# A change to a kernel

A Trainium2 kernel in Tile. Each change is traced through the code before it is run; then its result is given, and at the end why.

## The inputs

From the reference program:

~~~python
kernel_name = 'mk_gnn_preln_d1_gnn_r8_bad59f'
def setup_inputs(seed: int=0):
    np.random.seed(seed)
    _w = jnp.asarray
    def _rec_inputs():
        import jax
        import jax.numpy as jnp
        _gk = jax.random.key(seed)
        x = -0.0003713 + 1 * jax.random.normal(jax.random.fold_in(_gk, 1), (12500, 256), jnp.float32)
        src = jax.random.randint(jax.random.fold_in(_gk, 2), (200000,), 0, 12500, jnp.int32)
        dst = jnp.minimum((12500 * jax.random.uniform(jax.random.fold_in(_gk, 3), (200000,)) ** 2.0).astype(jnp.int32), 99999)
        _o = jnp.argsort(dst, stable=True)
        src = src[_o]
        dst = dst[_o]
        return (x, src, dst)
    x, src, dst = _rec_inputs()
    def _L0_gnn_setup():
        import jax, jax.numpy as jnp
        import numpy as np
        N, HID, HEADS = (6250, 256, 8)
        D = HID // HEADS
        E = 100000
        def _gnn_layer(x, edge_index, Wq, bq, Wk, bk, Wv, bv, Wskip, bskip, gamma, beta):
            n = x.shape[0]
            src, dst = (edge_index[0], edge_index[1])
            q = (x @ Wq + bq).reshape(n, HEADS, D)
            k = (x @ Wk + bk).reshape(n, HEADS, D)
            v = (x @ Wv + bv).reshape(n, HEADS, D)
            logits = jnp.einsum('ehd,ehd->eh', q[dst], k[src]) / jnp.sqrt(jnp.float32(D))
            seg_max = jax.ops.segment_max(logits, dst, num_segments=n)
            expv = jnp.exp(logits - seg_max[dst])
            denom = jax.ops.segment_sum(expv, dst, num_segments=n)
            attn = expv / denom[dst]
            agg = jax.ops.segment_sum(attn[:, :, None] * v[src], dst, num_segments=n)
            out = agg.reshape(n, HID) + (x @ Wskip + bskip)
            h = jax.nn.gelu(out, approximate=False)
            y = x + h
            mu = jnp.mean(y, axis=-1, keepdims=True)
            var = jnp.var(y, axis=-1, keepdims=True)
            return (y - mu) / jnp.sqrt(var + 1e-05) * gamma + beta
        key = jax.random.key(seed)
        ks = jax.random.split(key, 12)
        s = 0.02
        x = jax.random.normal(ks[0], (N, HID), dtype=jnp.float32)
        edge_index = jax.random.randint(ks[1], (2, E), 0, N, dtype=jnp.int64)
        Wq = jax.random.normal(ks[2], (HID, HID), dtype=jnp.float32) * s
        bq = jnp.zeros((HID,), dtype=jnp.float32)
        Wk = jax.random.normal(ks[3], (HID, HID), dtype=jnp.float32) * s
        bk = jnp.zeros((HID,), dtype=jnp.float32)
        Wv = jax.random.normal(ks[4], (HID, HID), dtype=jnp.float32) * s
        bv = jnp.zeros((HID,), dtype=jnp.float32)
        Wskip = jax.random.normal(ks[5], (HID, HID), dtype=jnp.float32) * s
        bskip = jnp.zeros((HID,), dtype=jnp.float32)
        gamma = jnp.ones((HID,), dtype=jnp.float32)
        beta = jnp.zeros((HID,), dtype=jnp.float32)
        return {'x': x, 'edge_index': edge_index, 'Wq': Wq, 'bq': bq, 'Wk': Wk, 'bk': bk, 'Wv': Wv, 'bv': bv, 'Wskip': Wskip, 'bskip': bskip, 'gamma': gamma, 'beta': beta}
    _L0_gnn_all = _L0_gnn_setup()
    _L0_gnn_in = {k: v for k, v in _L0_gnn_all.items() if k in ('Wq', 'bq', 'Wk', 'bk', 'Wv', 'bv', 'Wskip', 'bskip', 'gamma', 'beta')}
    del _L0_gnn_all
    return {'x': x, 'src': src, 'dst': dst, 'L0_gnn_Wq': _L0_gnn_in['Wq'], 'L0_gnn_bq': _L0_gnn_in['bq'], 'L0_gnn_Wk': _L0_gnn_in['Wk'], 'L0_gnn_bk': _L0_gnn_in['bk'], 'L0_gnn_Wv': _L0_gnn_in['Wv'], 'L0_gnn_bv': _L0_gnn_in['bv'], 'L0_gnn_Wskip': _L0_gnn_in['Wskip'], 'L0_gnn_bskip': _L0_gnn_in['bskip'], 'L0_gnn_gamma': _L0_gnn_in['gamma'], 'L0_gnn_beta': _L0_gnn_in['beta']}
~~~

## The kernel

This version passes the check below. Parts that the changes do not touch are left out, as marked.

~~~python
import bisect
import math
from contextlib import ExitStack
import concourse.bass as bass
import concourse.tile as tile
from concourse import mybir
from concourse._compat import with_exitstack
from concourse.bass import ds
from concourse.masks import make_identity
F32 = mybir.dt.float32
BF16 = mybir.dt.bfloat16
I32 = mybir.dt.int32
AF = mybir.ActivationFunctionType
OP = mybir.AluOpType
AX = mybir.AxisListType
# ... lines 16 to 21 left out
P = 128
HEADS = 8
# ... lines 24 to 26 left out
S = 8
K = 3
CH = K * P
# ... lines 30 to 32 left out
USED = {WNN: 30, WN: 60}
# ... lines 34 to 39 left out
ROOM = 128
# ... lines 41 to 43 left out
def gnn_kernel(ctx: ExitStack, tc: tile.TileContext, x, src, dst, Wq, bq, Wk, bk, Wv, bv,
               Wskip, bskip, gamma, beta, out):
    nc = tc.nc
    N, HID = x.shape
    E = src.shape[0]
# ... lines 49 to 56 left out
    dram = ctx.enter_context(tc.tile_pool(name="dram", bufs=1, space=DRAM))
# ... lines 58 to 60 left out
    ident = consts.tile([P, P], F32, name="ident")
# ... lines 62 to 68 left out
    gam = consts.tile([P, HID], F32, name="gam")
# ... lines 70 to 75 left out
        return nc.scalar.dma_start(t, bass.AP(tensor=a.tensor, offset=a.offset,
                                              ap=[[0, t.shape[0]], [1, HID]]))
    def pieces(b3, b, scale):
        with tc.tile_pool(name="pcs", bufs=1) as pool:
            left = pool.tile([3, 3, HID], F32, name="left")
# ... lines 81 to 105 left out
        ps = psum.tile([P, KC, P], F32, name="ps_t")
# ... lines 107 to 112 left out
        st = pool.tile([P, n, 6], F32, name="st")
# ... lines 114 to 120 left out
    def project(plan, check):
# ... lines 122 to 140 left out
        with tc.tile_pool(name="proj_c", bufs=1) as cpool, \
                tc.tile_pool(name="proj", bufs=2) as pool, \
                tc.tile_pool(name="proj_ps", bufs=2, space=PSUM) as psum:
# ... lines 144 to 159 left out
            def measure(i):
                g = group[i]
                b, n = i - starts[g], sizes[g]
                if b == 0:
                    st = pool.tile([P, 4, 6], F32, name="st", bufs=3)
                    mv = pool.tile([P, 4, 2], F32, name="mv", bufs=4)[:, :n, :]
                    nr = pool.tile([P, 4, 2], F32, name="nr", bufs=4)[:, :n, :]
                    sd = pool.tile([P, 4], F32, name="sd", bufs=3)[:, :n]
                    at[g] = st, mv, nr, sd
                nc.vector.bn_stats(at[g][0][:, b, :], x_in[g][:, b, :])
# ... lines 170 to 173 left out
            def spread(g):
                nc.scalar.activation(at[g][3], at[g][1][:, :, 1], AF.Sqrt, bias=eps)
# ... lines 176 to 193 left out
            def turn(i):
                ps = psum.tile([P, KC, P], F32, name="ps_t")
                h = h_of[group[i]][:, i - starts[group[i]], :]
                for c in range(KC):
                    nc.tensor.transpose(ps[:, c, :], h[:, c * P:(c + 1) * P], ident)
                hT = pool.tile([P, KC, P], F32, name="hT", bufs=4)
                nc.scalar.copy(hT, ps)
                return hT
# ... lines 202 to 218 left out
            rooted, waiting, full, ends = [], [], [], [a + n for a, n in zip(starts, sizes)]
            filler, rest = aside(zero, biases), 0
            def stats(g):
                nonlocal measured, summed, counted
                for j in range(starts[g], ends[g]):
                    measure(j)
                for j in range(starts[g], ends[g]):
                    gather_up(j)
                measured = summed = ends[g]
                counted = g + 1
# ... lines 229 to 250 left out
            for i in range(NBLK):
# ... lines 252 to 312 left out
                if rest == 0:
                    rest = next(plan, NBLK)
# ... lines 315 to 319 left out
    def queries(q_tab):
        with tc.tile_pool(name="qry", bufs=2) as pool, \
                tc.tile_pool(name="qry_ps", bufs=2, space=PSUM) as psum:
            for b in range(NBLK):
                h = pool.tile([P, HID], F32, name="h_q")
                nc.sync.dma_start(h, h_tab[b * P:(b + 1) * P, :])
                hT, _ = transposed(pool, psum, h)
# ... lines 327 to 334 left out
    def finish(pool, psum, n, xt, sums, weights, h, b_s, bet, o):
# ... lines 336 to 341 left out
        for b in range(n):
            hT, _ = transposed(pool, psum, h[:, b, :])
# ... lines 344 to 353 left out
        nc.vector.scalar_tensor_tensor(nm, mean, -1.0, rstd, op0=OP.mult, op1=OP.mult)
        for b in range(n):
            nc.scalar.activation(o[:, b, :], o[:, b, :], AF.Identity, scale=rstd[:, b:b + 1],
                                 bias=nm[:, b:b + 1])
        nc.vector.tensor_mul(o, o, gam[:, None, :].to_broadcast([P, n, HID]))
        nc.gpsimd.tensor_add(xt, xt, bet[:, None, :].to_broadcast([P, n, HID]))
        nc.vector.tensor_add(o, o, xt)
# ... lines 361 to 369 stand in the diff
    pl = ctx.enter_context(tc.tile_pool(name="plan", bufs=1))
    flag = pl.tile([1, 3], I32, name="flag")
    idx = pl.tile([P, S, K, NST], I32, name="idx")
    d0_row = pl.tile([1, NST * S], I32, name="d0_row")
    slot_row = pl.tile([1, NSLOT // 2, 4], I32, name="slot_row")
    near = pl.tile([6 * S, S * WN], BF16, name="near")
    near_n = pl.tile([6 * S, 4 * WNN + 4 * WN], BF16, name="near_n")
    e_tab = dram.tile([NST, 6 * S, CH], BF16, name="e_tab")
    pen_tab = dram.tile([NST, 2, S, CH + 1], F32, name="pen_tab")
# ... lines 379 to 385 stand in the diff
    with tc.If(fits > 0) as branch:
        table = dram.tile([S, NT, SUMS], F32, name="table")
        walk_streams(tc, N, HID, NST, KL, many, ident, idx, d0_row, slot_row, near, near_n, e_tab, pen_tab,
                     h_tab, kv_tab, table, x, out, w_q, w_s, one_row, b_q3, b_s3, b_o3,
                     gam, eps)
    with branch.Else():
        gtab = dram.tile([NP + P, SUMS + HEADS], F32, name="gtab")
# ... lines 393 to 395 left out
        with tc.tile_pool(name="gfin", bufs=2) as pool, \
                tc.tile_pool(name="gfin_c", bufs=1) as cpool, \
                tc.tile_pool(name="gfin_ps", bufs=2, space=PSUM) as psum:
# ... lines 399 to 402 left out
            for b0 in range(0, NBLK, NB):
                xt = pool.tile([P, NB, HID], F32, name="x_f")
                sums = pool.tile([P, NB, SUMS], F32, name="sums")
# ... lines 406 to 428 left out
    return bass.AP(tensor=a.tensor, offset=a.offset + first + n - 1, ap=[a.ap[0], [-1, n]])
def fetch_edges(nc, t, a, E, C):
    full, rest = divmod(E, C)
# ... lines 432 to 436 left out
def load_edges(nc, pool, a, E, C, fill, name):
    t = pool.tile([P, C], I32, name=name)
    nc.gpsimd.memset(t, fill)
    fetch_edges(nc, t, a, E, C)
    return t
def load_next(nc, pool, dst, E, C, N):
    nxt = pool.tile([P, 1], I32, name="nxt_i")
    nc.vector.memset(nxt, N)
    starts = E // C if E % C else E // C - 1
# ... lines 446 to 457 stand in the diff
    worst = pool.tile([P, 2], F32, name="worst")
    nc.vector.memset(worst, 0.0)
    zero = ep.tile([1, 1], I32, name="zero_i")
    nc.vector.memset(zero, 0)
    edges = []
    for fill, name in ((N, "edges_i"), (0, "edges_s")):
        edges.append(ep.tile([P, C], I32, name=name))
        nc.gpsimd.memset(edges[-1], fill)
    dst_i, src_i = edges
# ... lines 467 to 473 stand in the diff
                   allow_small_or_imprecise_dtypes=True)
# ... lines 475 to 484 stand in the diff
    nxt_i = load_next(nc, ep, dst, E, C, N)
    fetch_edges(nc, src_i, src, E, C)
    for t in (dst_p, src_p):
        nc.gpsimd.dma_start(t[0:1, :], zero)
    d = ep.tile([P, C + 1], F32, name="chk_d")
    def check():
        nc.scalar.copy(d[:, C:], nxt_i)
# ... lines 492 to 495 left out
        for _ in range(3):
            yield 1
        nc.vector.tensor_reduce(worst[:, 0:1], d[:, :C], AX.X, OP.max)
        for _ in range(3):
            yield 1
    def plan():
        M = slot_row.shape[1] * 2
        due = pool.tile([1, M], I32, name="due")
        nc.gpsimd.iota(due, pattern=[[1, M // 2], [0, 2]], base=0, channel_multiplier=0)
        pad = pool.tile([NST, 1], F32, name="pad")
        nc.gpsimd.memset(pad, PAD)
        for t, a in ((dst_p, dst_i), (src_p, src_i)):
            nc.gpsimd.dma_start(t[1:, 0].rearrange("(p c) -> p c", c=C), a)
# ... lines 509 to 529 stand in the diff
        nc.vector.tensor_copy(at_i, at)
        yield 1
# ... lines 532 to 537 stand in the diff
        def limits(s):
            nc.scalar.activation(past[:, s, :], slot, AF.Relu, scale=-128.0, bias=lim[:, s:s + 1])
        for i in range(2 * S):
            t, tab = ((dch, dst_p), (sch, src_p))[i // S]
            nc.gpsimd.indirect_dma_start(
                out=t[:, i % S, :], out_offset=None, in_=tab[:, :],
                in_offset=bass.IndirectOffsetOnAxis(ap=at_i[:, i % S:i % S + 1], axis=0))
# ... lines 545 to 550 stand in the diff
        d0 = pool.tile([NST, S], F32, name="d0")
        nc.vector.tensor_copy(d0, dch[:, :, 0])
        nc.vector.tensor_copy(d0[0:1, 1:], dch[0:1, 1:, 1])
        nc.vector.memset(d0[0:1, 0:1], 0.0)
        nc.vector.tensor_tensor(d0, d0, last, op=OP.min)
# ... lines 556 to 559 left out
        turn = pool.tile([NST, S], F32, name="turn")
        nc.vector.tensor_copy(turn, dch[:, :, CH - 1])
        nc.vector.tensor_tensor(turn, turn, last, op=OP.min)
# ... lines 563 to 575 left out
        nc.gpsimd.dma_start(d0_row, bass.AP(tensor=d0_d.tensor, offset=d0_d.offset,
                                          ap=[[0, 1], [1, NST * S]]))
# ... lines 578 to 583 left out
        def each(t, a, function, scale, bias):
            for s in range(S):
                nc.scalar.activation(t[:, s], a[:, s], function, scale=scale, bias=bias)
                yield 1
        def row(r):
            return pool.tile([NST, S, CH], BF16, name="row5", bufs=3)
        def stored(r, t):
            nc.gpsimd.dma_start(e_tab[:, r * S:(r + 1) * S, :], t)
# ... lines 592 to 622 left out
        behind = tables()
# ... lines 624 to 638 left out
        line = pool.tile([1, 2, S], F32, name="line")
# ... lines 640 to 644 left out
        bad = pool.tile([1, 3, S], F32, name="bad")
        nc.vector.tensor_sub(bad[:, 0], nn[:, 1:], line[:, 1, :])
        for i, w in enumerate((WNN, WN)):
            nc.vector.tensor_scalar(bad[:, 0, i * 4:i * 4 + 4], bad[:, 0, i * 4:i * 4 + 4],
                                    float(USED[w]), None, op0=OP.is_gt)
        cnt = pool.tile([1, 1, S], F32, name="cnt")
# ... lines 651 to 657 stand in the diff
        done, more_b = done[:, 0], done[:, 1]
        done3 = done.rearrange("o (t s) -> o t s", s=S)
        lead_i = pool.tile([1, S], I32, name="lead_i")
        lead = pool.tile([1, S], F32, name="lead")
        nc.vector.tensor_scalar(lead, cnt[:, 0], float(P - 1), None, op0=OP.add)
# ... lines 663 to 673 left out
        nc.vector.tensor_scalar(full, done, float(P), None, op0=OP.is_ge)
# ... lines 675 to 699 left out
        wide = pool.tile([P, 3, F], F32, name="wide")
        nc.gpsimd.dma_start(wide, bass.AP(tensor=gvu_d.tensor, offset=gvu_d.offset,
                                        ap=[[0, P], [F, 3], [1, F]]))
        num = pool.tile([P, F], F32, name="num")
        nc.gpsimd.iota(num, pattern=[[1, F]], base=0, channel_multiplier=0,
                       allow_small_or_imprecise_dtypes=True)
        k = pool.tile([P, 8], F32, name="k")
        nc.gpsimd.iota(k[:, 0:1], pattern=[[0, 1]], base=0, channel_multiplier=1,
                       allow_small_or_imprecise_dtypes=True)
# ... lines 709 to 734 left out
        ps = psum.tile([1, 3, P], F32, name="ps_w")
# ... lines 736 to 748 left out
        ps = psum.tile([2, P], F32, name="ps_w")
# ... lines 750 to 766 left out
        for _ in behind:
            yield 1
    return plan(), check()
def make_near(tc, near, near_n):
    nc = tc.nc
    wide = S * WN
    with tc.tile_pool(name="near", bufs=1) as pool:
        def iota(t, pattern, base=0):
            nc.gpsimd.iota(t, pattern=pattern, base=base, channel_multiplier=0,
                           allow_small_or_imprecise_dtypes=True)
        pi = pool.tile([6 * S, 2], I32, name="near_p")
        nc.gpsimd.iota(pi, pattern=[[0, 2]], base=0, channel_multiplier=1)
# ... lines 779 to 787 left out
        for out, cols in ((near, wide), (near_n, near_n.shape[1])):
# ... lines 789 to 828 left out
            if cols < wide:
                ends = pool.tile([6 * S, 1], F32, name="near_e")
# ... lines 831 to 836 left out
def walk_streams(tc, N, HID, NST, KL, many, ident, idx, d0_row, slot_row, near, near_n, e_tab, pen_tab, h_tab,
                 kv_tab, table, x, out, w_q, w_s, one_row, b_q3, b_s3, b_o3, gam, eps):
    nc = tc.nc
    KV = kv_tab.shape[1]
    SUMS = HID + HEADS
    D = HID // HEADS
    SH = S * HEADS
    KC = HID // P
    NT = table.shape[1]
# ... lines 846 to 848 left out
    def keep(ins):
        before = latest.get(ins.ins.engine)
        if before is not None:
            tc.add_manual_dep(ins.ins, before, mybir.DependencyInfo(
                mybir.DependencyClass.NoSync, mybir.DependencyReason.DATA), reason="kept order")
        latest[ins.ins.engine] = ins.ins.name
        return ins
# ... lines 856 to 859 left out
    class Pair:
# ... lines 861 to 863 left out
        def places(self):
            self.sums = self.pool.tile([P, 2, SUMS], F32, name="sums")
# ... lines 866 to 871 left out
        def fetch(self):
            self.places()
            nodes = loaded(slot_row[0:1, self.m, 0:2], N - P)
            rows = loaded(slot_row[0:1, self.m, 2:4], S * NT - P)
            for b, (node, row) in enumerate(zip(nodes, rows)):
                self.keep(nc.sync.dma_start(self.sums[:, b, :], tab[ds(row, P), :]))
                self.keep(nc.sync.dma_start(self.x[:, b, :], x[ds(node, P), :]))
                self.keep(nc.sync.dma_start(self.h[:, b, :], h_tab[ds(node, P), :]))
        def divisors(self):
            self.den = self.pool.tile([P, 2, HEADS], F32, name="den")
            self.keep(nc.vector.tensor_scalar(self.den, self.sums[:, :, :HEADS], 1e-30, None,
                                              op0=OP.max))
            self.keep(nc.vector.reciprocal(self.den, self.den))
        def turn(self):
            ps = self.ps_h()
            for b in range(2):
                for c in range(KC):
                    self.keep(nc.tensor.transpose(ps[:, b, c, :], self.h[:, b, c * P:(c + 1) * P],
                                                  ident))
            self.hT = self.pool.tile([P, 2, KC, P], F32, name="hT")
            self.keep(nc.scalar.copy(self.hT, ps))
        def divide(self):
            self.keep(nc.vector.tensor_mul(
                self.o.rearrange("p b (h d) -> p b h d", h=HEADS),
                self.sums[:, :, HEADS:].rearrange("p b (h d) -> p b h d", h=HEADS),
                self.den[:, :, :, None].to_broadcast([P, 2, HEADS, D])))
        def skip(self):
            self.ps = self.ps_o()
            self.keep(nc.tensor.matmul(self.ps, one_row, b_s3, start=True, stop=False,
                                       skip_group_check=True))
            for b in range(2):
                for c in range(KC):
                    self.keep(nc.tensor.matmul(self.ps[:, b, :], self.hT[:, b, c, :], w_s[:, c, :],
                                               start=False, stop=False, skip_group_check=True))
        def add(self):
            for b in range(2):
                self.keep(nc.tensor.matmul(self.ps[:, b, :], ident, self.o[:, b, :], start=False,
                                           stop=True, skip_group_check=True))
        def gelu(self):
# ... lines 911 to 920 stand in the diff
            self.rstd = self.pool.tile([P, 2], F32, name="rstd" + self.own, bufs=self.depth)
            self.keep(nc.scalar.activation(self.rstd, self.mv[:, :, 1], AF.Sqrt, bias=eps))
        def factors(self):
            self.nm = self.pool.tile([P, 2], F32, name="nm" + self.own, bufs=self.depth)
            self.keep(nc.vector.reciprocal(self.rstd, self.rstd))
            self.keep(nc.vector.scalar_tensor_tensor(self.nm, self.mv[:, :, 0], -1.0, self.rstd,
                                                     op0=OP.mult, op1=OP.mult))
        def normal(self):
            for b in range(2):
                self.keep(nc.scalar.activation(self.g[:, b, :], self.g[:, b, :], AF.Identity,
                                               scale=self.rstd[:, b:b + 1],
                                               bias=self.nm[:, b:b + 1]))
        def shifted(self):
            self.xb = hot_ps.tile([P, 2, HID], F32, name="ps_hot")
            self.keep(nc.tensor.matmul(self.xb, one_row, b_o3, start=True, stop=False,
                                       skip_group_check=True))
            for b in range(2):
                self.keep(nc.tensor.matmul(self.xb[:, b, :], ident, self.x[:, b, :], start=False,
                                           stop=True, skip_group_check=True))
        def scale(self):
            self.keep(nc.vector.tensor_mul(self.g, self.g,
                                           gam[:, None, :].to_broadcast([P, 2, HID])))
            self.keep(nc.vector.tensor_add(self.y, self.g, self.xb))
        def store(self, b):
            if b == 0 and not self.own:
                self.nodes = loaded(slot_row[0:1, self.m, 0:2], N - P)
            ins = self.keep(nc.sync.dma_start(out[ds(self.nodes[b], P), :], self.y[:, b, :]))
            tc.declare_no_dep(ins.ins, group="stores", reason="a node's row is the same in every block")
            tc.add_to_no_dep_group("stores", ins.ins)
    class Last(Pair):
# ... lines 951 to 954 left out
        def places(self):
# ... lines 956 to 960 left out
            self.o = self.g = self.sums[:, :, HEADS:]
            self.y = self.x
        def fetch_rows(self):
            self.places()
            self.nodes = loaded(slot_row[0:1, self.m, 0:2], N - P)
# ... lines 966 to 971 stand in the diff
            for b, row in enumerate(self.rows):
                self.keep(nc.sync.dma_start(self.sums[:, b, :], tab[ds(row, P), :]))
    rest = []
    with ExitStack() as es:
        def pool_of(name, bufs, **kw):
            return es.enter_context(tc.tile_pool(name=name, bufs=bufs, **kw))
# ... lines 978 to 985 left out
        hot_ps = pool_of("hot_ps", 2, space=PSUM)
# ... lines 987 to 997 left out
        def nodes(c):
# ... lines 999 to 1001 left out
        def table_of(function):
            keep(nc.scalar.activation(dummy[:, 1:2], dummy[:, 0:1], function))
        def tiles_of(c):
            return KL if c == NST - 1 else K
        step = [dict() for _ in range(NST + 3)]
        def where(s):
            return (0, NARROW[s], WNN) if s in NARROW else (s // 2 - 1, s % 2 * WN, WN)
# ... lines 1009 to 1018 left out
        def windows(c):
            hw = step[c]["hw"] = hold.tile([P, 3, HID], F32, name="hw")
            for s, node in enumerate(nodes(c)):
                i, at, w = where(s)
# ... lines 1023 to 1026 left out
            ps = hot_ps.tile([P, 2, KC, P], F32, name="ps_hot")[:, :len(tiles)]
# ... lines 1028 to 1040 left out
            ps = hot_ps.tile([P, 2, HID], F32, name="ps_hot")[:, :n]
# ... lines 1042 to 1049 left out
        def gather(c, j, behind=None):
            t = gath.tile([P, S, KV], F32, name="kv")
            for s in range(S):
# ... lines 1053 to 1055 left out
                if s == 0 and behind:
                    tc.add_manual_dep(ins.ins, behind, mybir.DependencyInfo(
# ... lines 1058 to 1060 left out
        waiting = []
        def gather_row(t, c, j, s, behind):
# ... lines 1063 to 1065 left out
            tc.add_manual_dep(ins.ins, behind, mybir.DependencyInfo(
                mybir.DependencyClass.Sync, mybir.DependencyReason.DATA),
                reason="turn of the gathers")
        def turns(behind, n=1):
            for _ in range(n):
                if waiting:
                    gather_row(*waiting.pop(0), behind)
        def gather_next(c, j):
            if c + 2 < NST and j < tiles_of(c + 2):
                t = gath.tile([P, S, KV], F32, name="kv")
                step[c + 2].setdefault("kv", []).append(t)
                waiting.extend((t, c + 2, j, s) for s in range(S))
# ... lines 1078 to 1081 left out
            ps = hot_ps.tile([P, S * WN], F32, name="ps_hot")
# ... lines 1083 to 1087 left out
        def hot_n(c, j):
            n = near_n.shape[1]
            if j == 0:
                step[c]["to_n"] = hot.tile([P, K, n], F32, name="to_n", bufs=1)
            ps = hot_ps.tile([P, S * WN], F32, name="ps_hot")[:, :n]
            keep(nc.tensor.matmul(ps, step[c]["et"][:, j * P:(j + 1) * P], near_n, start=True,
                                  stop=True))
            turns(latest[PE])
            keep(nc.scalar.activation(step[c]["to_n"][:, j, :], ps, AF.Relu, scale=-1.0,
                                      bias=ones))
# ... lines 1098 to 1108 left out
        def times(c, j, half):
            g = step[c]
            k = g["kv"][j][:, 4 * half:4 * half + 4, :HID].rearrange("p (a b) d -> p a b d", a=2)
            keep(nc.vector.tensor_tensor(k, g["qe", half].rearrange("p b a d -> p a b d"), k,
                                         op=OP.mult))
        def total(c, j):
            g = step[c]
            if j == 0:
                g["L"] = work.tile([P, K, SH], F32, name="L")
            keep(nc.vector.tensor_reduce(g["L"][:, j, :].rearrange("p (s h) -> p s h", s=S),
                                         g["kv"][j][:, :, :HID].rearrange(
                                             "p s (h d) -> p s h d", h=HEADS),
                                         AX.X, OP.add))
        logits = xt_ps.tile([P, 512], F32, name="ps_x")
        def weight(j):
            at = (0, K * P, K * P + SH)[j]
            return logits[:, at:at + SH]
        def turn(c, j):
            g = step[c]
            g["xt"] = logits
            keep(nc.tensor.transpose(g["xt"][:SH, j * P:(j + 1) * P], g["L"][:, j, :], ident))
            turns(latest[PE])
            if j == 0:
                keep(nc.scalar.copy(g["xt"][:SH, 0:1],
                                    low0 if c == 0 else step[c - 1]["M"][:, CH - 1:]))
        def maxima(c):
            g = step[c]
            n = tiles_of(c) * P
            X, R, pen = g["xt"][:SH, :n], g["xt"][SH:, :n], g["pen"]
# ... lines 1138 to 1150 left out
        def products(c):
            step[c]["vw"] = [work.tile([P, S, SUMS], F32, name="vw", bufs=K) for _ in range(K)]
# ... lines 1153 to 1160 left out
        def weigh(c, j):
            g = step[c]
            t = g["vw"][j]
            wj = weight(j).rearrange("p (s h) -> p s h", s=S)
            keep(nc.vector.tensor_tensor(
                t[:, :, HEADS:].rearrange("p s (h d) -> p s h d", h=HEADS),
                wj[:, :, :, None].to_broadcast([P, S, HEADS, D]),
                g["kv"][j][:, :, HID:].rearrange("p s (h d) -> p s h d", h=HEADS), op=OP.mult))
            if j == 0:
                keep(nc.vector.tensor_tensor(t[:, :, :HEADS], wj, wden[c % 2], op=OP.mult))
        def add_up(c, i, tiles=range(K)):
            g = step[c]
            streams = [s for s in range(S) if where(s)[0] == i]
            if tiles[0] == 0:
                g["ps", i] = (hot_ps.tile([P, 2 * HID], F32, name="ps_hot")
                              if i == 1 or i == 2 and c > NST - 3 else
                              ag_ps.tile([P, 2 * HID], F32, name="ps_a"))[:, :SUMS]
            ps = g["ps", i]
            for j in tiles:
                for s in streams:
                    _, at, w = where(s)
                    keep(nc.tensor.matmul(ps[at:at + w, :],
                                          g["to_n"][:, j, i * P + at:i * P + at + w],
                                          g["vw"][j][:, s, :], start=j == 0,
                                          stop=j == tiles_of(c) - 1, skip_group_check=True))
            turns(latest[PE])
            if tiles[-1] < tiles_of(c) - 1:
                return
# ... lines 1189 to 1204 stand in the diff
        assert all(len(ms) == 1 for c, ms in due.items() if c < NST)
        rest = due.get(NST - 1, []) + due.get(NST, [])
        extra = [m for m in rest if m >= SURE]
        rest = [m for m in rest if m < SURE]
# ... lines 1209 to 1222 left out
        for half in range(2):
# ... lines 1224 to 1233 left out
        for j in range(K - 1):
# ... lines 1235 to 1241 left out
            turn(0, j)
        assert len(rest) <= 4
        lasts, banks = [], {}
        def room(i):
            if i % 2 == 0:
                room.tile = gath.tile([P, S, KV], F32, name="kv").rearrange("p s d -> p (s d)")
            half = S * KV // 2
# ... lines 1249 to 1255 stand in the diff
        def last(i):
# ... lines 1257 to 1263 stand in the diff
            pair_next = None
            if c in due:
                pair_next = Pair(fin, due[c][0],
                                 lambda: hot_ps.tile([P, 2, KC, P], F32, name="ps_hot"),
# ... lines 1268 to 1272 left out
            for half in range(2):
                times(c, K - 1, half)
                spread(c + 1, 0, half)
            if before:
                before.factors()
                before.normal()
                before.shifted()
            total(c, K - 1)
# ... lines 1281 to 1289 stand in the diff
            if before:
                before.scale()
                before.store(0)
            if c:
                add_up(c - 1, 0, range(K - 1, K))
                add_up(c - 1, 1)
            maxima(c)
            if c:
                add_up(c - 1, 2)
            turn_back(c)
# ... lines 1300 to 1305 stand in the diff
                pair.skip()
            for half in range(2):
                times(c + 1, 0, half)
                spread(c + 1, 1, half)
            total(c + 1, 0)
            weigh(c, 0)
            gather_next(c, 0)
            if pair:
                table_of(AF.Gelu)
                pair.divide()
            if pair_next:
# ... lines 1317 to 1325 stand in the diff
                queries(c + 2, 0)
            if pair:
                pair.gelu()
            turn(c + 1, 0)
            if c + 2 < NST:
                turn_windows(c + 2, 1)
                hot_e(c + 2, 0)
                queries(c + 2, 1)
                for i in range(1, S // 2):
# ... lines 1335 to 1347 stand in the diff
            add_up(c, 0, range(K - 1))
            if c + 2 < NST:
# ... lines 1350 to 1359 stand in the diff
                pair.root()
                table_of(AF.Exp)
# ... lines 1362 to 1445 stand in the diff
            with tc.If(many > 0):
                for m in extra:
                    p = Pair(fin, m, lambda: hot_ps.tile([P, 2, KC, P], F32, name="ps_hot"),
                             lambda: ag_ps.tile([P, 2 * HID], F32, name="ps_a").rearrange(
                                 "p (b d) -> p b d", b=2), lambda ins: ins)
                    for stage in (p.fetch, p.turn, p.skip, p.divisors, p.divide, p.add, p.gelu,
                                  p.stats, p.root, p.factors, p.normal, p.shifted, p.scale):
# ... lines 1453 to 1455 left out
def walk_partitions(tc, src, dst, N, NP, HID, ident, flag, q_tab, kv_tab, table, dram):
    nc = tc.nc
    E = src.shape[0]
    KV = kv_tab.shape[1]
    D = HID // HEADS
    SUMS = HID + HEADS
    ROW = SUMS + HEADS
    T = 8
    C = -(-E // (P * T)) * T
    NCHUNK = C // T
    NBLK = NP // P
# ... lines 1467 to 1473 left out
    with tc.tile_pool(name="zero", bufs=1) as pool:
# ... lines 1475 to 1487 left out
    same = edge.tile([P, C], F32, name="same")
    slot = edge.tile([P, C], I32, name="slot")
    label = edge.tile([P, 2], F32, name="label")
    with tc.tile_pool(name="prep", bufs=1) as pool:
# ... lines 1492 to 1498 left out
        nc.gpsimd.iota(own, pattern=[[0, 1]], base=NP, channel_multiplier=1,
                       allow_small_or_imprecise_dtypes=True)
# ... lines 1501 to 1513 left out
    small = walk.enter_context(tc.tile_pool(name="small", bufs=3))
# ... lines 1515 to 1529 left out
    for c in range(NCHUNK):
# ... lines 1531 to 1533 left out
        X = small.tile([P, HEADS, T + 1], F32, name="X")
# ... lines 1535 to 1546 left out
        R = small.tile([P, HEADS, T + 1], F32, name="R")
# ... lines 1548 to 1582 left out
    with tc.tile_pool(name="mrg", bufs=1) as pool, \
            tc.tile_pool(name="mrg_ps", bufs=1, space=PSUM) as psum:
        firsts = pool.tile([P, ROW], F32, name="firsts")
        ld = nc.sync.dma_start(firsts, table[NP:, :])
        for s in scatters[-6 * T:]:
            tc.add_manual_dep(ld.ins, s.ins.name,
# ... lines 1589 to 1593 left out
        ps = psum.tile([P, 2, P], F32, name="ps_lab")
# ... lines 1595 to 1603 left out
        wide = pool.tile([P, HEADS, P], F32, name="wide")
# ... lines 1605 to 1623 left out
        step = pool.tile([P, P], F32, name="step")
        nc.gpsimd.iota(step, pattern=[[-1, P]], base=0, channel_multiplier=1,
                       allow_small_or_imprecise_dtypes=True)
# ... lines 1627 to 1629 left out
        before = pool.tile([P, 2, P], F32, name="before")
# ... lines 1631 to 1634 left out
        where = pool.tile([P, 2], F32, name="where")
        nc.vector.scalar_tensor_tensor(where, prior, float(OFF), label, op0=OP.mult, op1=OP.add)
# ... lines 1637 to 1650 left out
def sort_edges(tc, src_i, dst_i, sorted_d, ident, nblk):
    nc = tc.nc
    C = dst_i.shape[1]
    with tc.tile_pool(name="srt", bufs=1) as one, tc.tile_pool(name="srt2", bufs=2) as two, \
            tc.tile_pool(name="srt_ps", bufs=1, space=PSUM) as psum:
        lane = one.tile([P, P], F32, name="lane")
        nc.gpsimd.iota(lane, pattern=[[1, P]], base=0, channel_multiplier=0,
                       allow_small_or_imprecise_dtypes=True)
        step = one.tile([P, P], F32, name="s_step")
        nc.gpsimd.iota(step, pattern=[[1, P]], base=0, channel_multiplier=-1,
                       allow_small_or_imprecise_dtypes=True)
        above = one.tile([P, P], F32, name="above")
        below = one.tile([P, P], F32, name="below")
        nc.vector.tensor_scalar(above, step, 0.0, None, op0=OP.is_gt)
        nc.vector.tensor_scalar(below, step, 0.0, None, op0=OP.is_lt)
# ... lines 1666 to 1676 left out
        base = one.tile([P, nblk], F32, name="base")
# ... lines 1678 to 1694 left out
        nc.tensor.matmul(ps_a, above, base, start=True, stop=True)
        nc.tensor.matmul(ps_b, ones, base, start=True, stop=True)
# ... lines 1697 to 1720 left out
            at = two.tile([P, 1], I32, name="at")
            nc.vector.tensor_add(at, pos[:, 0:1], pos[:, 1:2])
            nc.vector.tensor_add(base, base, ps)
            pair = two.tile([P, 2], I32, name="pair")
# ... lines 1725 to 1754 left out
~~~

## The check

Each version is built for the chip and then run in the instruction-level simulator with its race detector on. The run must end, and the outputs must be finite and agree with the reference within bounds. A version can fail by a data race, a semaphore race, a deadlock, NaN or inf, wrong values, a read of memory that it has not written, or a refusal by the build. The simulator fills memory that was never written with NaN and refuses most reads of bytes that still belong to an earlier tile. Tile gives a tile its slot at its first write; tiles of one tag take their slots in the order in which the code first writes them, while other ready work may be reordered; a deadlock over slots is found when the kernel is built.

## Change 1, to the kernel above

~~~diff
--- before.py
+++ after.py
@@ -361,9 +361,9 @@
     LEN = -(-E // S)
     NST = -(-(LEN + LEN // 128) // (CH - 1))
     KL = next(n for n in range(1, K + 1)
-              if (NST - 1) * (CH - 1) + n * P - 1 - LEN >= min(ROOM, NST * (CH - 1) - LEN))
-    assert KL > 1
-    SLACK = (NST - 1) * (CH - 1) + KL * P - 1 - LEN
+              if S * ((NST - 1) * (CH - 1) + n * P - 1) - E >= ROOM)
+    assert KL == 1
+    HOLDS = (NST - 1) * (CH - 1) + KL * P - 1
     NT = NP + P
     NSLOT = (NBLK + S - 1) // 2 * 2
     assert NSLOT <= P
@@ -379,7 +379,7 @@
     with tc.tile_pool(name="pln", bufs=1) as pool, tc.tile_pool(name="pln_e", bufs=1) as ep, \
             tc.tile_pool(name="pln_ps", bufs=1, space=PSUM) as psum:
         with tc.manual_schedule():
-            project(*make_plan(tc, pool, ep, psum, src, dst, N, LEN, NST, SLACK, NT, dram, ident,
+            project(*make_plan(tc, pool, ep, psum, src, dst, N, HOLDS, NST, NT, dram, ident,
                                flag, idx, d0_row, slot_row, e_tab, pen_tab))
     fits = nc.values_load(flag[0:1, 0:1], min_val=0, max_val=1)
     many = nc.values_load(flag[0:1, 2:3], min_val=0, max_val=1)
@@ -446,12 +446,13 @@
     nc.gpsimd.dma_start(nxt[:starts], bass.AP(tensor=dst.tensor, offset=dst.offset + C,
                                               ap=[[C, starts], [1, 1]]))
     return nxt
-def make_plan(tc, pool, ep, psum, src, dst, N, LEN, NST, SLACK, NT, dram, ident, flag, idx, d0_row,
+def make_plan(tc, pool, ep, psum, src, dst, N, HOLDS, NST, NT, dram, ident, flag, idx, d0_row,
               slot_row, e_tab, pen_tab):
     nc = tc.nc
     E = src.shape[0]
     STEP = CH - 1
-    C = -(-max(E, (S - 1) * LEN + SLACK + STEP * NST + 1) // P)
+    SPARE = S * HOLDS - E
+    C = -(-max(E, (S - 1) * HOLDS + STEP * NST + 1) // P)
     dst_p = dram.tile([1 + P * C, 1], I32, name="dst_p")
     src_p = dram.tile([1 + P * C, 1], I32, name="src_p")
     d0_d = dram.tile([NST, S], I32, name="d0_d")
@@ -467,7 +468,7 @@
     ones = pool.tile([NST, S, CH], BF16, name="row_ones")
     nc.gpsimd.memset(ones, 1.0)
     begin = pool.tile([NST, S + 1], F32, name="begin")
-    nc.gpsimd.iota(begin[:, :S], pattern=[[LEN, S]], base=0, channel_multiplier=0,
+    nc.gpsimd.iota(begin[:, :S], pattern=[[HOLDS, S]], base=-SPARE - 1, channel_multiplier=0,
                    allow_small_or_imprecise_dtypes=True)
     step = pool.tile([NST, 1], F32, name="step")
     nc.gpsimd.iota(step, pattern=[[0, 1]], base=0, channel_multiplier=STEP,
@@ -475,10 +476,13 @@
     slot = pool.tile([NST, CH], F32, name="slot_n")
     nc.gpsimd.iota(slot, pattern=[[1, CH]], base=0, channel_multiplier=0,
                    allow_small_or_imprecise_dtypes=True)
-    hd = ep.tile([NST, S - 1, SLACK + 1], I32, name="hd")
+    nth = pool.tile([NST, SPARE + 1], F32, name="nth")
+    nc.gpsimd.iota(nth, pattern=[[1, SPARE + 1]], base=1, channel_multiplier=0,
+                   allow_small_or_imprecise_dtypes=True)
+    hd = ep.tile([NST, S - 1, SPARE + 2], I32, name="hd")
     ld = ep.tile([NST, 1], I32, name="ld")
-    nc.gpsimd.dma_start(hd, bass.AP(tensor=dst.tensor, offset=dst.offset + LEN - 1,
-                                  ap=[[0, NST], [LEN, S - 1], [1, SLACK + 1]]))
+    nc.gpsimd.dma_start(hd, bass.AP(tensor=dst.tensor, offset=dst.offset + HOLDS - SPARE - 1,
+                                  ap=[[0, NST], [HOLDS, S - 1], [1, SPARE + 2]]))
     nc.gpsimd.dma_start(ld, bass.AP(tensor=dst.tensor, offset=dst.offset + E - 1,
                                   ap=[[0, NST], [1, 1]]))
     fetch_edges(nc, dst_i, dst, E, C)
@@ -509,21 +513,27 @@
         for r in (3, 4):
             nc.gpsimd.dma_start(e_tab[:, r * S:(r + 1) * S, :], ones)
         yield LANDED
-        hf = ep.tile([NST, S - 1, SLACK + 1], F32, name="hf")
+        hf = ep.tile([NST, S - 1, SPARE + 2], F32, name="hf")
         for a in (0, 4):
             nc.scalar.copy(hf[:, a:min(a + 4, S - 1)], hd[:, a:min(a + 4, S - 1)])
             yield 1
-        last = pool.tile([NST, S], F32, name="last")
-        nc.vector.tensor_copy(last[:, :S - 1], hf[:, :, 0])
-        nc.vector.tensor_copy(last[:, S - 1:], ld)
-        nc.vector.tensor_tensor(hf[:, :, 1:], hf[:, :, 1:],
-                                hf[:, :, 0:1].to_broadcast([NST, S - 1, SLACK]), op=OP.is_equal)
-        yield 2
-        more = pool.tile([NST, S - 1], F32, name="more")
-        nc.vector.tensor_reduce(more, hf[:, :, 1:], AX.X, OP.add)
-        yield 2
+        mark = pool.tile([NST, S - 1, SPARE + 1], F32, name="mark", tag="wide")
+        fit = pool.tile([NST, S - 1, SPARE + 1], F32, name="fit", tag="row5", bufs=3)
+        top = pool.tile([NST, S], F32, name="top")
+        nc.vector.memset(top[:, 0:1], float(SPARE + 1))
+        nc.vector.tensor_tensor(mark, hf[:, :, 1:], hf[:, :, :SPARE + 1], op=OP.not_equal)
+        yield 1
+        nc.vector.tensor_tensor(mark, mark, nth[:, None, :].to_broadcast([NST, S - 1, SPARE + 1]),
+                                op=OP.mult)
+        yield 1
+        for s in range(1, S):
+            nc.vector.scalar_tensor_tensor(fit[:, s - 1], mark[:, s - 1], top[:, s - 1:s],
+                                           mark[:, s - 1], op0=OP.is_le, op1=OP.mult)
+            nc.vector.tensor_reduce(top[:, s:s + 1], fit[:, s - 1], AX.X, OP.max)
+            if s % 3 == 0:
+                yield 1
         nc.vector.memset(begin[:, S:], float(E))
-        nc.vector.tensor_add(begin[:, 1:S], begin[:, 1:S], more)
+        nc.vector.tensor_add(begin[:, :S], begin[:, :S], top)
         at = pool.tile([NST, S], F32, name="at_f")
         nc.vector.tensor_scalar(at, begin[:, :S], step, None, op0=OP.add)
         at_i = pool.tile([NST, S], I32, name="at_i")
@@ -532,6 +542,19 @@
         lim = pool.tile([NST, S], F32, name="lim")
         nc.vector.tensor_sub(lim, begin[:, 1:], at)
         nc.vector.tensor_scalar(lim, lim, 128.0, 128.0, op0=OP.mult, op1=OP.add)
+        last = pool.tile([NST, S], F32, name="last")
+        def ends():
+            for s in range(1, S):
+                nc.vector.scalar_tensor_tensor(fit[:, s - 1], mark[:, s - 1], top[:, s:s + 1],
+                                               hf[:, s - 1, :SPARE + 1], op0=OP.is_equal,
+                                               op1=OP.mult)
+                if s % 4 == 3:
+                    yield
+            yield
+            nc.vector.tensor_reduce(last[:, :S - 1], fit, AX.X, OP.add)
+            nc.vector.tensor_copy(last[:, S - 1:], ld)
+            yield
+        behind = ends()
         dch = pool.tile([NST, S, CH], I32, name="dch", tag="dch")
         sch = pool.tile([NST, S, CH], I32, name="sch", tag="sch")
         past = pool.tile([NST, S, CH], BF16, name="past")
@@ -545,6 +568,7 @@
             if i % 2:
                 if i > 2:
                     limits(i // 2 - 1)
+                    next(behind, None)
                 yield -1
         limits(S - 1)
         yield -GATHERED
@@ -651,7 +675,7 @@
         nc.vector.tensor_sub(cnt[:, 0], nn[:, 1:], nn[:, :S])
         nc.vector.tensor_scalar(bad[:, 1], cnt[:, 0], float(P), None, op0=OP.is_lt)
         nc.vector.memset(bad[:, 2], 0.0)
-        nc.vector.tensor_scalar(bad[:, 2, :S - 1], more[0:1, :], float(SLACK), None, op0=OP.is_ge)
+        nc.vector.tensor_scalar(bad[:, 2, :S - 1], top[0:1, 1:], 1.0, None, op0=OP.is_lt)
         yield from spend(2)
         F = NST * S
         done = ep.tile([1, 2, F], F32, name="done2", tag="chk_d")
@@ -911,10 +935,12 @@
             self.keep(nc.scalar.activation(self.g, self.ps, AF.Gelu))
         def stats(self):
             self.keep(nc.vector.tensor_add(self.g, self.g, self.h))
+            self.measured(self.g)
+        def measured(self, g):
             st = self.pool.tile([P, 2, 6], F32, name="st")
             self.mv = self.pool.tile([P, 2, 2], F32, name="mv" + self.own, bufs=self.depth)
             for b in range(2):
-                self.keep(nc.vector.bn_stats(st[:, b, :], self.g[:, b, :]))
+                self.keep(nc.vector.bn_stats(st[:, b, :], g[:, b, :]))
             for b in range(2):
                 self.keep(nc.vector.bn_aggr(self.mv[:, b, :], st[:, b, :]))
         def root(self):
@@ -966,6 +992,15 @@
             for b, node in enumerate(self.nodes):
                 self.keep(nc.sync.dma_start(self.x[:, b, :], x[ds(node, P), :]))
                 self.keep(nc.sync.dma_start(self.h[:, b, :], h_tab[ds(node, P), :]))
+        def more(self):
+            self.keep(nc.gpsimd.tensor_add(self.g, self.g, self.h))
+        def measure(self):
+            self.measured(self.g)
+        def graded(self):
+            self.keep(nc.gpsimd.tensor_mul(self.g, self.g,
+                                           gam[:, None, :].to_broadcast([P, 2, HID])))
+        def lifted(self):
+            self.keep(nc.vector.tensor_add(self.y, self.g, self.xb))
         def find_sums(self):
             self.rows = loaded(slot_row[0:1, self.m, 2:4], S * NT - P)
         def fetch_sums(self):
@@ -1189,16 +1224,29 @@
             if i == 0:
                 g["sums"] = work.tile([P, 3, SUMS], F32, name="sums_w", bufs=1)
                 g["nodes"] = nodes(c)
-            keep(nc.scalar.copy(g["sums"][:, i, :], ps))
-            if c + 1 < NST:
+            def kept():
+                keep(nc.scalar.copy(g["sums"][:, i, :], ps))
+            def carried():
+                if c + 1 < NST:
+                    for s in streams:
+                        at = where(s)[1]
+                        keep(nc.scalar.copy(step[c + 1]["kv"][0][0:1, s, HID - HEADS:],
+                                            ps[at:at + 1, :]))
+            def stored():
                 for s in streams:
-                    at = where(s)[1]
-                    keep(nc.scalar.copy(step[c + 1]["kv"][0][0:1, s, HID - HEADS:],
-                                        ps[at:at + 1, :]))
-            for s in streams:
-                _, at, w = where(s)
-                keep(nc.sync.dma_start(table[s, ds(g["nodes"][s], USED[w]), :],
-                                       g["sums"][at + 1:at + 1 + USED[w], i, :]))
+                    _, at, w = where(s)
+                    keep(nc.sync.dma_start(table[s, ds(g["nodes"][s], USED[w]), :],
+                                           g["sums"][at + 1:at + 1 + USED[w], i, :]))
+            if c == NST - 2:
+                carried()
+                g.setdefault("left", []).extend((kept, stored))
+            else:
+                kept()
+                carried()
+                stored()
+        def kept_sums(c):
+            for each in step[c].pop("left", ()):
+                each()
         due = {}
         for m in range(NPAIR):
             due.setdefault(min(NST, FIN_FIRST + m * FIN_RATE // 32), []).append(m)
@@ -1249,7 +1297,7 @@
             return room.tile[:, i % 2 * half:i % 2 * half + half]
         def bank(i):
             def get():
-                if i % 2 == 0:
+                if i // 2 not in banks:
                     banks[i // 2] = qe_ps.tile([P, 2, 2, HID], F32, name="ps_qe")
                 return banks[i // 2][:, i % 2]
             return get
@@ -1257,7 +1305,7 @@
             if i < len(rest):
                 lasts.append(Last(fin, rest[i], room(i),
                                   lambda: hot_ps.tile([P, 2, KC, P], F32, name="ps_hot"),
-                                  bank(i), keep))
+                                  bank((0, 1, 3, 2)[i]), keep))
                 lasts[i].fetch_rows()
         pair = before = None
         for c in range(NST - 1):
@@ -1281,9 +1329,6 @@
             if c:
                 weigh(c - 1, K - 1)
                 gather_next(c - 1, K - 1)
-            if c == NST - 2:
-                for i in range(2):
-                    last(i)
             if c + 2 < NST:
                 turn_windows(c + 2, 0)
             turn(c, K - 1)
@@ -1300,6 +1345,8 @@
             for j in range(K):
                 hot_n(c, j)
             weights(c)
+            if c == NST - 2:
+                break
             if pair:
                 pair.turn()
                 pair.divisors()
@@ -1317,9 +1364,6 @@
                 pair_next.fetch()
             if before:
                 before.store(1)
-            if c == NST - 2:
-                for i in range(2, 4):
-                    last(i)
             if pair:
                 pair.add()
             if c + 2 < NST:
@@ -1335,13 +1379,8 @@
                     hot_e(c + 2, i)
             for half in range(2):
                 times(c + 1, 1, half)
-                if tiles_of(c + 1) == K:
-                    spread(c + 1, K - 1, half)
+                spread(c + 1, K - 1, half)
             total(c + 1, 1)
-            if c == NST - 2:
-                for p in lasts[:2]:
-                    p.turn()
-                    p.skip()
             weigh(c, 1)
             gather_next(c, 1)
             turn(c + 1, 1)
@@ -1350,10 +1389,6 @@
                 penalties(c + 2)
             if c + 3 < NST:
                 prefetch(c + 3)
-            if c == NST - 2:
-                weigh(c, K - 1)
-                older, pair, before = pair, pair_next, None
-                break
             if pair:
                 table_of(AF.Sqrt)
                 pair.stats()
@@ -1362,84 +1397,99 @@
             before, pair = pair, pair_next
             if c > 1:
                 step[c - 2] = None
-        c = NST - 1
-        n = tiles_of(c)
-        table_of(AF.Exp)
-        if n == K:
-            for half in range(2):
-                times(c, K - 1, half)
-            total(c, K - 1)
-            turn(c, K - 1)
-        add_up(c - 1, 0, range(K - 1, K))
+        a, c = NST - 2, NST - 1
+        older, pair = pair, pair_next
+        pairs = [p for p in (older, pair) if p]
+        if pair:
+            pair.fetch()
+            pair.ps_o = bank(2)
+        if before:
+            before.store(1)
+        for i in range(len(rest)):
+            last(i)
+        if older:
+            older.turn()
+            older.divisors()
+        for half in range(2):
+            times(c, 0, half)
+        total(c, 0)
+        if older:
+            older.skip()
+        weigh(a, 0)
+        turn(c, 0)
+        if older:
+            older.divide()
+            older.add()
         maxima(c)
-        add_up(c - 1, 1)
+        weigh(a, 1)
         turn_back(c)
-        add_up(c - 1, 2)
-        for j in range(n):
-            hot_n(c, j)
+        if older:
+            table_of(AF.Gelu)
+            older.gelu()
+        weigh(a, 2)
+        for i in range(3):
+            add_up(a, i)
         products(c)
-        for j in range(1, n):
-            weigh(c, j)
         weights(c)
+        hot_n(c, 0)
+        if older:
+            older.stats()
+        kept_sums(a)
         if pair:
             pair.turn()
-            pair.skip()
             pair.divisors()
             pair.divide()
+            pair.skip()
+            pair.add()
         weigh(c, 0)
-        table_of(AF.Gelu)
         if pair:
-            pair.add()
             pair.gelu()
-        if older:
-            older.stats()
+        for i in range(3):
+            add_up(c, i, range(1))
+        kept_sums(c)
+        for p in lasts[:2]:
+            p.turn()
+            p.skip()
         for p in lasts:
             p.find_sums()
-        for i in range(3):
-            add_up(c, i, range(n))
         for p in lasts:
             p.fetch_sums()
+        table_of(AF.Sqrt)
         if pair:
             pair.stats()
-        table_of(AF.Sqrt)
-        for p in (older, pair):
-            if p:
-                p.root()
-        for p in lasts[2:3]:
+        for p in pairs:
+            p.root()
+        for p in lasts[2:]:
             p.turn()
             p.skip()
-        for p in (older, pair):
-            if p:
-                p.factors()
-                p.normal()
-        for p in (older, pair):
-            if p:
-                p.shifted()
+        for p in pairs:
+            p.factors()
+            p.normal()
+        for p in pairs:
+            p.shifted()
         table_of(AF.Gelu)
-        for p in lasts[3:]:
-            p.turn()
-            p.skip()
-        for p in (older, pair):
-            if p:
-                p.scale()
-                p.store(0)
-                p.store(1)
+        for p in pairs:
+            p.scale()
+            p.store(0)
+            p.store(1)
         for p in lasts:
             p.divisors()
             p.divide()
             p.add()
             p.gelu()
+            p.more()
         table_of(AF.Sqrt)
         for i in range(len(lasts) + 2):
             if i < len(lasts):
-                lasts[i].stats()
+                lasts[i].measure()
                 lasts[i].root()
             if 0 < i <= len(lasts):
                 lasts[i - 1].factors()
                 lasts[i - 1].normal()
+                lasts[i - 1].graded()
                 lasts[i - 1].shifted()
             if i > 1:
-                lasts[i - 2].scale()
+                lasts[i - 2].lifted()
                 lasts[i - 2].store(0)
                 lasts[i - 2].store(1)
         if extra:
~~~

### Trace

1. The hunks in order.
- Constants: `KL` must now be 1, and `HOLDS` replaces `LEN`/`SLACK`.
- `make_plan` call and signature: `SPARE` is added and `C` is re-derived.
- `begin`, `nth`, `hd`: iota base and the shape of the DMA from `dst`.
- Plan body: `mark` (tag "wide"), `fit` (tag "row5"), `top`; `last` moves into a generator `ends()`.
- Gather loop: `next(behind, None)`. The `bad` test reads `top`.
- `Pair.stats` is split; `Last` gains `more`, `measure`, `graded`, `lifted`.
- `add_up`: split into `kept`, `carried`, `stored`, with two deferred at `c == NST - 2`.
- `bank`/`last`: PSUM order (0,1,3,2).
- Loop: breaks at `NST - 2` after `weights(c)`.
- Tail: rewritten, touching `hot_ps`, `ag_ps`, `qe_ps`, `logits`, `sums_w`.

2. Constants. E=200000, S=8, CH-1=383, LEN=25000. NST = ceil(25195/383) = 66. For n=1, 65*383+128-1 = 25022, and 8*25022-200000 = 176 >= 128, so KL=1 and the assertion holds. HOLDS=25022, SPARE=176. The last step holds slots 1..127 after offset 24895, which gives 25022 edges; the count is consistent.

3. Stream starts. `begin[s]` = 25022s - 177 + top[s]. With top[0]=177, begin[0]=0. `hd` reads dst at 25022s-177+j for j=0..177. The highest index is 175154, below 200000. `mark` at j' is (hf[j'+1] != hf[j'])*(j'+1), so top is the offset of a node's first edge. The condition `is_le top[s-1]` bounds the stream length by 25022. The last stream has 25023-top[7] edges, at most 25022 when top >= 1, and `top < 1` is flagged bad. The arithmetic closes.

4. Padded tables. 7*25022+383*66+1 = 200433 and C=1566, so there are 200449 rows. The largest gather start is 175154+24895 = 200049, plus 384 is 200433, which is inside.

5. Is `last` complete before `d0` reads it? `ends()` yields at s=3, at s=7, once more, and after the reduce. The gather loop calls `next` for i=3,5,...,15, seven times. The reduce and the `ld` copy happen on the fourth call. `hf` is no longer overwritten by its own comparison, so `hf[s-1, top-1]` is the node before the boundary. `fit` is fully written for indices 0..6. `last` closes.

6. Tags. `mark` and `fit` are 7*177*4 = 4956 bytes each. "row5" tiles are 8*384*2 = 6144 bytes and "wide" is 3*528*4 = 6336 bytes, so neither tag grows. placeholder The whole total cannot be formed from the printed lines.

7. Does the shared `logits` bank lose step 64's weights? `weight(0)` is columns 0..63, and `turn(65,0)` writes columns 0..127 of the lower rows. The tail has `weigh(a, 0)` before `turn(c, 0)`. `weight(1)` at 384 and `weight(2)` at 448 lie outside that. `weigh(a, 2)` comes after `turn_back(65)`, whose body is left out; it is harmless if that body covers only `tiles_of(65)` = 1 tile.

8. The carried row. `carried()` writes `kv[0][0:1, s, 248:]` of step 65. `times(c, 0)` and `total(c, 0)` read `:HID` first, and both stand before `add_up(a, i)`. `weigh(c, 0)` comes after. This order is right.

9. Banks. `pair.ps_o = bank(2)` uses `banks[1][:, 0]`. `lasts[3]` later gets the same half through `bank(2)`, after `pair.gelu()` has read it. Each half is 2*256*4 = 2048 bytes, one bank, so a `start=True` in one half does not clear the other half's bits; the Trainium skill's PSUM page limits the clearing to the output's bank. `if i // 2 not in banks` makes the tile once whichever half comes first.

10. Deferred sums and `hot_ps` slots. `hot_ps = pool_of("hot_ps", 2, space=PSUM)` gives two slots, and every `name="ps_hot"` tile shares them. In `add_up` the choice is `i == 1 or i == 2 and c > NST - 3`. For a=64, 64 > 63 is true, so:
- i=0 takes a `ps_a` tile;
- i=1 takes hot tile A;
- i=2 takes hot tile B.
For each, `carried()` runs at once, while `kept` goes to `g["left"]`. `kept` is `keep(nc.scalar.copy(g["sums"][:, i, :], ps))`, so it is an accessor of A and of B. Neither slot is free until that copy has run.

11. What is written between? The tail reads `for i in range(3): add_up(a, i)`, then `products(c)`, `weights(c)`, `hot_n(c, 0)`, `older.stats()`, and only then `kept_sums(a)`. `hot_n` does `ps = hot_ps.tile([P, S * WN], ...)[:, :n]`, which is tile C of the same tag. Its first write is `keep(nc.tensor.matmul(ps, ...))`, followed by `keep(nc.scalar.activation(step[c]["to_n"][:, j, :], ps, AF.Relu, ...))`.

12. Can the copies overtake that activation on ScalarE to free a slot? `keep` adds a dependency from each instruction to `latest[ins.ins.engine]`. `kept(a,1)` and `kept(a,2)` are issued through `keep` after the Relu activation, so they are chained behind it. The cycle is:
- the C matmul waits for the slot of A (or B);
- A is released after `kept(a,1)`, B after `kept(a,2)`;
- both copies are ordered after the Relu of `hot_n(65,0)`;
- that Relu reads C and waits for the C matmul.
Nothing in the cycle depends on timing.

13. Could one hot tile be free another way? Both slots are held by tiles whose last reader is a deferred copy, and the hot tiles before them (such as those of `older.turn()`) were needed by earlier work and give no third slot. In the old tail the copy was issued inside each `add_up`, so no later hot tile came between the matmuls and the copy. Step 65's own `add_up` calls copy immediately, since 65 != NST-2, so they add no second fault.

14. Other new accesses. The `gpsimd` operations in `more` and `graded` use `g`, `h` and `gam`, all in SBUF; `lifted` reads PSUM `xb` on VectorE, which is legal. Step 65's `kv[0]` gather has eight rows queued at c=63, and the tail's `times(c, 0)` is no earlier than its former place.

15. Weighing. The plan arithmetic, tags and `qe_ps` banks close. The certain fault is the slot cycle on `ps_hot`: two tiles held by deferred copies, with a third requested before them in kept order. It is found over slots when the kernel is built, before anything could be simulated, so the forecast is deadlock.

Verdict before the run: it deadlocks (chance of passing: 4 in 100).

### Result

The version deadlocked.

~~~text
DeadlockException: Deadlock detected!
Tile ps_hot_23785 (needed by I-23786, InstMatmult from kernel.py::1128) is waiting for a slot of tag 'ps_hot' (without tag= or offset=, a tile's tag is its name) of pool 'hot_ps' (bufs=2); all of that tag's slots are held by ps_hot_23762, ps_hot_23771.
If the tiles on a line above must be live at the same time, raise bufs= for their tag or give some of them another tag.
  line 1801, in kernel: with _tile.TileContext(nc) as tc:
~~~

## Trying a fix

Steps 10 to 12 found this fault. The holders `ps_hot_23762` and `ps_hot_23771` are the tiles of `add_up(a, 1)` and `add_up(a, 2)`; `ps_hot_23785`, needed by matmul I-23786 at line 1128, is the tile of `hot_n(c, 0)`. A repair must issue `kept_sums(a)` before `hot_n(c, 0)`.

~~~diff
--- before.py
+++ after.py
@@ -1432,8 +1432,8 @@
         products(c)
         weights(c)
+        kept_sums(a)
         hot_n(c, 0)
         if older:
             older.stats()
-        kept_sums(a)
         if pair:
             pair.turn()
~~~

The copies now stand before the Relu in ScalarE's kept order and need only step 64's matmuls, so both hot slots come free for `hot_n(c, 0)`. The copies still follow `carried`, `products` and `weights`, and no tile is added. The remaining risk is a fault that the deadlock hid: left-out bodies such as `turn_back` with one tile in the last step, or the new plan arithmetic. The message listed no other waiting tile. Chance of passing: 77 in 100.

The patched version passed the check.

The pass confirms that the slot cycle is gone and that no fault behind it fails the check; the patched version was not run on a chip. The patch cures the fault. It gives up only the deferral of step 64's copies past the Relu. "must issue `kept_sums(a)`" is too strong: one hot tile's copy there is enough for that slot, and the message also names more `bufs` or another tag. "need only step 64's matmuls" omits the one `sums_w` slot, which step 63's stores must leave first.

## Why change 1 failed

Tile frees a slot only after its tile's last access, and `keep` fixes each engine's order. A copy that `keep` places behind the Relu of a new `ps_hot` tile therefore cannot free the slot for that tile. The error message names the waiting tile and the two holders; `keep` in the code gives the ordering.

The kernel before the change had the same two slots and the same `hot_n`, but its `add_up` issued the copy itself.

On a chip. The build stops while the instructions are being ordered, so no program exists and nothing reaches a chip.

The trace in hindsight. The forecast was right. Steps 10 to 12 decided it.

Step 7 rests partly on the left-out body of `turn_back`, and step 6 could form no total. The later pass settles both doubts as far as the check goes, because the repair leaves those lines alone. The other recounted figures hold: 66 steps, 25022, 176, 200449 rows, and the fourth `next`.

To carry over. When a tile's last read is deferred in a chain that fixes each engine's order, count the tiles of its tag whose last read is still to come at every later first write. If they fill `bufs` and those reads are in the same engine's chain as the new tile's own reader, one of them must stand before that reader, or the new tile needs a slot from elsewhere.
